# A change to a kernel

A Trainium2 kernel in raw Bass. Each change is traced through the code before it is run; then its result is given, and at the end why.

## The inputs

The reference program's inputs, by name, type and shape:

~~~text
L0_attn_x: float32 [8, 512, 256]
L0_attn_Wq: float32 [256, 256]
L0_attn_bq: float32 [256]
L0_attn_Wk: float32 [256, 256]
L0_attn_bk: float32 [256]
L0_attn_Wv: float32 [256, 256]
L0_attn_bv: float32 [256]
L0_attn_Wo: float32 [256, 256]
L0_attn_bo: float32 [256]
L0_ffn_w_gate: float32 [704, 256]
L0_ffn_w_up: float32 [704, 256]
L0_ffn_w_down: float32 [256, 704]
L1_attn_W_qkvz: float32 [256, 4096]
L1_attn_W_ba: float32 [256, 16]
L1_attn_conv_w: float32 [3072, 1, 4]
L1_attn_dt_bias: float32 [8]
L1_attn_A_log: float32 [8]
L1_attn_norm_weight: float32 [128]
L1_attn_W_out: float32 [1024, 256]
L1_ffn_fast_b: float32 [16, 16]
L1_ffn_w_fc: float32 [1024, 256]
L1_ffn_w_proj: float32 [256, 1024]
L1_ffn_u: float32 [1024, 16]
L1_ffn_v: float32 [16, 256]
L1_ffn_gate: float32 []
~~~

## The kernel

This version passes the check below. Parts that the changes do not touch are left out, as marked.

~~~python
from contextlib import ExitStack
import concourse.bass as bass
from concourse import mybir
from concourse.bass import ds
F32 = mybir.dt.float32
F32R = mybir.dt.float32r
I32 = mybir.dt.int32
BF16 = mybir.dt.bfloat16
ACT = mybir.ActivationFunctionType
ALU = mybir.AluOpType
AX = mybir.AxisListType
P = 128
B, N, D = 8, 512, 256
TPS = N // P
NT = B * TPS
DC = D // P
EPS_LN = 1e-5
BIG = 1e30
def row_to_all(v):
    return v.partition_broadcast(P)
def flat(ap):
    return ap.rearrange("p a b -> p (a b)")
class Stage:
    def __init__(self, nc, ctx, sems, name):
        self.nc, self.ctx, self.sems, self.name = nc, ctx, sems, name
    def sb(self, name, shape, dt=F32):
        return self.ctx.enter_context(self.nc.sbuf_tensor(f"{self.name}_{name}", shape, dt))
    def bank(self, name):
        return self.ctx.enter_context(self.nc.psum_tensor(f"{self.name}_{name}", [P, 512], F32))
    def sem(self, name):
        handle = self.nc.alloc_semaphore(name=f"{self.name}_{name}")
        self.sems.append(handle)
        return handle
# ... lines 34 to 37 left out
def attention(nc, sems, x, X, C, Wq, bq, Wk, bk, Wv, bv, Wo, bo):
    H = 16
    DK = D // H
    HS = 32
    GH = P // HS
# ... lines 43 to 49 stand in the diff
    AUG = DK
    RQ = 6
    RP = 4
    LAG = 2
    PAIRS = UNITS // 2
    HALF = P // 2
    with ExitStack() as ctx:
        st = Stage(nc, ctx, sems, "at")
        sb, bank, sem = st.sb, st.bank, st.sem
        ident = C["ident"]
        wq, wk = sb("wq", [P, DC, D]), sb("wk", [P, DC, D])
        wv, wo = sb("wv", [P, DC, D]), sb("wo", [P, DC, D])
        bqc, bkc, bqs = sb("bqc", [P, DC]), sb("bkc", [P, DC]), sb("bqs", [P, DC])
# ... lines 63 to 69 stand in the diff
        QS, KS = [sb(f"QS{i}", [P, W]) for i in range(2)], [sb(f"KS{i}", [P, W]) for i in range(2)]
        Vp = [sb(f"Vp{i}", [P, TPS, H, HS]) for i in range(2)]
        nm = [sb(f"nm{i}", [P, TPS, P]) for i in range(2)]
        PT = [sb(f"PT{i}", [P, GH, W]) for i in range(RP)]
# ... lines 74 to 76 left out
        OT = [sb(f"OT{i}", [P, DC, W]) for i in range(2)]
# ... lines 78 to 81 left out
        x_in = [sem(f"x_in{b}") for b in range(B)]
        w_in, b_in, o_in = sem("w_in"), sem("b_in"), sem("o_in")
        zero_done, const_step, id_done, iota_done = sem("zero_done"), sem("const_step"), sem("id_done"), sem("iota_done")
        m16_step, bias_step, ln_step, decay_done, qk_init = sem("m16_step"), sem("bias_step"), sem("ln_step"), sem("decay_done"), sem("qk_init")
        q_in, k_in = [sem(f"q_in{i}") for i in range(RQ)], [sem(f"k_in{i}") for i in range(RQ)]
        sum_out, rs_in, rs_out, rc_in = ([sem(f"{n}{i}") for i in range(2)] for n in ("sum_out", "rs_in", "rs_out", "rc_in"))
# ... lines 88 to 97 stand in the diff
        def at(s):
            return divmod(s, TPS)
        def has(u):
            return 0 <= u < UNITS
        def seq(b):
            return 0 <= b < B
        def ge(eng, s, n):
            if n > 0:
                eng.wait_ge(s, n)
        first, last = -4 * TPS, (UNITS + 3) * TPS
# ... lines 108 to 111 left out
        def set_of(s, i):
            return ring[(4 * (s - first) + i) % 3]
        with nc.Block() as block:
            @block.sync
            def _(sp):
# ... lines 117 to 127 left out
                sp.wait_ge(qk_init, 2 * RQ)
                for s in range(first, last):
                    u, k = at(s)
                    v = u + 3
                    if k == 1 and has(v) and v % 2 == 0:
# ... lines 133 to 139 stand in the diff
                            sp.wait_ge(ks_done, w + 1)
                            for j in range(GH):
                                o = i * HALF + j * DK
                                sp.dma_start(KT[lane(v + i)][j * HS:j * HS + DK, :], KS[w % 2][o:o + DK, :]).then_inc(k_in[lane(v + i)], 16)
# ... lines 144 to 166 left out
            def _(pool):
# ... lines 168 to 176 left out
                nc.gpsimd.affine_select(out=ident[:, :], in_=ident[:, :], compare_op=ALU.not_equal, fill=1.0,
                                        base=0, pattern=[[-1, P]], channel_multiplier=1).then_inc(id_done, 1)
# ... lines 179 to 181 left out
                nc.gpsimd.affine_select(out=maskb[:, :], in_=maskb[:, :], compare_op=ALU.is_ge, fill=-BIG,
                                        base=0, pattern=[[-1, P]], channel_multiplier=1).then_inc(id_done, 1)
                pool.wait_ge(id_done, 2)
                nc.gpsimd.tensor_copy(identb[:, :], ident[:, :]).then_inc(id_done, 1)
                nc.gpsimd.memset(mhalf[:, :], -0.5)
                for i in range(2):
                    nc.gpsimd.memset(nm[i][:, :, :], 0.0).then_inc(id_done, 1)
# ... lines 189 to 207 stand in the diff
                        ge(pool, y_done, 2 * (b - 1))
                        pool.wait_ge(x_in[b - 1], 16)
                        nc.gpsimd.tensor_tensor(xb[:, :, :], X[:, (b - 1) * TPS:b * TPS, :],
                                                bo_row[:, :].unsqueeze(1).broadcast_to([P, TPS, D]), ALU.add).then_inc(xb_done, 1)
                    if g == 2 and k == 1 and seq(b - 1):
                        pool.wait_ge(mv_done, b * TPS)
                        nc.gpsimd.tensor_scalar(rstd[:, :], mv[:, :, 1], EPS_LN, 1.0, ALU.add, ALU.mult).then_inc(eps_done, 1)
                        pool.wait_ge(eps_done, b)
                        nc.gpsimd.tensor_tensor(rstd[:, :], rstd[:, :], mhalf[:, :], ALU.pow).then_inc(rstd_done, 1)
# ... lines 217 to 225 stand in the diff
                for s in range(first, last):
                    u, k = at(s)
# ... lines 228 to 237 stand in the diff
                        if first_of_pair:
                            w, c = v // 2, v // 2 % DC
                            act.wait_ge(pq_mm, w + 1)
                            if w >= 2:
                                act.wait_ge(q_in[lane(v - 4)], 16 * GH * turn(v - 4))
# ... lines 243 to 250 left out
                    if k == 1 and has(u - 1):
# ... lines 252 to 256 left out
                        nc.scalar.copy(Ob[i1][:, :], psO[:, :]).then_inc(ob_done, 1)
                    if k == 3 and g == 0 and seq(b + 1):
                        act.wait_ge(xt_mm, 2 * (b + 1) + 1)
                        nc.scalar.copy(xT[:, 0, :], psM[:, :]).then_inc(xt_act, 1)
# ... lines 261 to 267 stand in the diff
                nc.vector.tensor_scalar(m16[:, :], m16i[:, :], float(AUG), None, ALU.is_equal).then_inc(m16_step, 1)
                dve.wait_ge(m16_step, 3)
# ... lines 270 to 288 stand in the diff
                        nc.vector.reciprocal(RS[w % 2][:, :], RS[w % 2][:, :]).then_inc(ri_done, 1)
                    if k == 2 and has(u - 2) and u % 2 == 1:
                        w = (u - 3) // 2
                        bw, cw = divmod(w, DC)
                        dve.wait_ge(rc_in[w % 2], 16 * 2 * GH * (w // 2 + 1))
# ... lines 294 to 351 left out
            def _(pe):
# ... lines 353 to 367 left out
                def project_out(bb, h):
                    for i in range(2):
                        t = 2 * h + i
                        for c in range(DC):
                            last_ = nc.tensor.matmul(psM[:, i * D:(i + 1) * D], OT[bb % 2][:, c, t * P:(t + 1) * P], wo[:, c, :],
                                                     start=c == 0, stop=c == DC - 1)
                    last_.then_inc(wo_mm, 1)
                for s in range(first, last):
                    u, k = at(s)
                    b, g = divmod(u, NG)
                    if has(u):
                        n = W - k * P
                        if k == 0:
# ... lines 381 to 394 stand in the diff
                        b3, c3 = divmod(v // 2, DC)
                        pe.wait_ge(xt_act, b3 + 1)
                        pe.wait_ge(xt_dve, b3 + 1)
                        ge(pe, v_done, 2 * min((u + 1) // NG + 1, B))
# ... lines 399 to 401 left out
                        for c in range(DC):
                            last_ = nc.tensor.matmul(psM[:, :], wq[:, c, c3 * P:(c3 + 1) * P], xT[:, c, :], start=c == 0, stop=c == DC - 1)
# ... lines 404 to 418 left out
                    if 0 <= s - LAG < SLOTS:
                        u1, k1 = at(s - LAG)
                        n = W - k1 * P
# ... lines 422 to 430 stand in the diff
                        last_.then_inc(pv_mm, 1)
                    v = u + 2
                    if has(v):
                        n = (k + 1) * P
                        if k == 0:
                            pe.wait_ge(q_in[lane(v)], 16 * GH * turn(v))
                            pe.wait_ge(k_in[lane(v)], 16 * GH * turn(v))
                        for p in range(2):
# ... lines 439 to 445 stand in the diff
                                                 start=True, stop=False)
                        for p in range(2):
                            for i in range(2):
                                last_ = nc.tensor.matmul(set_of(s, 2 + p)[:, i, k * P:n], identb[:, :], maskb[:, :], start=False, stop=True)
                            last_.then_inc(s_mm, 1)
                    if first_of_pair:
                        pe.wait_ge(qs_done, (u + 3) // 2 + 1)
                        for c in range(DC):
                            last_ = nc.tensor.matmul(psM[:, :], wk[:, c, c3 * P:(c3 + 1) * P], xT[:, c, :], start=c == 0, stop=c == DC - 1)
# ... lines 455 to 474 left out
    I = w_gate.shape[0]
# ... lines 476 to 487 left out
        sb, bank, sem = st.sb, st.bank, st.sem
        ident = C["ident"]
# ... lines 490 to 512 left out
        xg_ready, xq_ready, xt_mm, xt_out = sem("xg_ready"), sem("xq_ready"), sem("xt_mm"), sem("xt_out")
# ... lines 514 to 517 left out
        LAG = 2
# ... lines 519 to 759 left out
def delta_rule(nc, sems, X, C, W_qkvz, W_ba, conv_w, dt_bias, A_log, norm_weight, W_out):
    H, DK, CK = 8, P, 64
    CPT = P // CK
    NCH = N // CK
    CONVK = conv_w.shape[2]
    LEVELS = 6
    W = TPS * P
    HP = H // 2
    EPS = 1e-6
    G_, EG_, KF_, BETA_ = range(4)
    with ExitStack() as ctx:
        st = Stage(nc, ctx, sems, "gd")
        sb, bank, sem = st.sb, st.bank, st.sem
        ident = C["ident"]
# ... lines 774 to 778 left out
        nw_row = sb("nw_row", [P, DK])
        tab = sb("tab", [P, 4, NT, H])
# ... lines 781 to 791 stand in the diff
        gates = nc.dram_tensor("gates", (NT * H, P), F32, kind="Internal").ap()
        glast = nc.dram_tensor("glast", (NT * H, CPT), F32, kind="Internal").ap()
        bk = [[bank(f"bk{e}{i}") for i in range(4)] for e in E2]
        c_in, cst, mstep = sem("c_in"), sem("cst"), sem("mask_step")
        gxs, gxt_mm, gxt_out, ba_mm, ba_out = (sem(n) for n in ("gxs", "gxt_mm", "gxt_out", "ba_mm", "ba_out"))
        gchain, gact, gpe, gdve, gates_out, egl_in = (sem(n) for n in ("gate_dve", "gate_act", "gate_pe", "gate_rows",
                                                                       "gates_out", "egl_in"))
        with ExitStack() as tmp:
# ... lines 800 to 806 left out
            with nc.Block() as block:
# ... lines 808 to 823 left out
                @block.gpsimd
# ... lines 825 to 832 stand in the diff
                        act.wait_ge(gxt_mm, b * DC)
                        nc.scalar.copy(xs[:, :, :], X[:, ds(b * TPS, TPS), :]).then_inc(gxs, 1)
                        act.wait_ge(gxt_mm, b * DC + 1)
                        nc.scalar.copy(xT[:, 0, :], bk[0][0][:, :]).then_inc(gxt_out, 1)
# ... lines 837 to 852 left out
                def _(dve):
                    dve.wait_ge(cst, 4)
                    step = [0]
                    def mask(ins):
# ... lines 857 to 867 stand in the diff
                        for src, dst in ((ii, mU[l]), (jj, mL[l] if l < LEVELS - 1 else None)):
                            if dst is not None:
                                mask(nc.vector.tensor_scalar(m2[:, :], src[:, :], l, 1, ALU.logical_shift_right, ALU.bitwise_and))
                                mask(nc.vector.tensor_tensor(dst[:, :], m1[:, :], m2[:, :], ALU.mult))
# ... lines 872 to 940 left out
        K_, Q_, V_ = range(3)
        CV = (1, 0, 2)
        WCOL = (1, 0, 3, 2)
        PK, PQ_, PZ, PV = range(1, 5)
# ... lines 945 to 951 stand in the diff
        Y = [[sb(f"Y{e}{j}", [P, W]) for j in range(3)] for e in E2]
        TH = two("TH", [P, W])
        PQ = two("PQ", [P, TPS, CPT, 2, CK])
        kT, vT = two("kT", [P, W]), two("vT", [P, W])
        zth, zz = two("zth", [P, W]), two("zz", [P, TPS, DK])
# ... lines 957 to 964 stand in the diff
        y = sb("y", [P, TPS, D])
        stats, mv, rstd = sb("stats", [P, TPS, 6]), sb("mv", [P, TPS, 2]), sb("rstd", [P, TPS])
        def two_sems(*names):
            return [[sem(f"{n}{e}") for e in E2] for n in names]
# ... lines 969 to 979 left out
        xs_ready, xt_mm, xt_out, op_mm, y_done, st_done, mv_done, eps_done, rstd_done, ln_done = (
            sem(n) for n in ("xs_ready", "xt_mm", "xt_out", "op_mm", "y_done", "st_done", "mv_done", "eps_done", "rstd_done", "ln_done"))
        def cols(ap):
            return ap.unsqueeze(2).broadcast_to([P, TPS, P])
        def q_view(pq):
# ... lines 985 to 998 stand in the diff
                    body(b, b * HP + hp, hp * 2, (b, hp * 2 + 2), False)
# ... lines 1000 to 1007 left out
        with nc.Block() as block:
            @block.sync
            def _(sp):
                with sp.Fori(0, B) as b:
                    with sp.Fori(0, HP) as hp:
                        it = b * HP + hp
                        for e in E2:
                            h = hp * 2 + e
                            sp.wait_ge(proj_mm[e], it * 4)
# ... lines 1017 to 1024 stand in the diff
                    for e in E2:
                        pool.wait_ge(conv_done[e], it * 3)
# ... lines 1027 to 1039 stand in the diff
                        pool.nop(nofuse=True)
                        nc.gpsimd.tensor_copy(tk[e][:, :, :], tab[:, :, ds(b * TPS, TPS), ds(h0 + e, 1)].rearrange("p f t a -> p f (t a)"))
# ... lines 1042 to 1104 left out
            def _(act):
# ... lines 1106 to 1150 left out
                def pair(b, it, h0, nxt, last):
                    if last and nxt:
                        load_x(nxt[0])
                    for l in range(1, LEVELS):
                        if l == XT_LEVEL and last and nxt:
# ... lines 1156 to 1169 stand in the diff
                            nc.scalar.activation(KE[e][:, t, :], O[e][:, t, :], ACT.Square, accum_out=ms[:, e, t:t + 1]).then_inc(ms_done[e], 1)
                    for n in range(NCH):
                        t, c = n // CPT, n % CPT
                        q0 = (1 - c) * CK
# ... lines 1174 to 1197 left out
            def _(dve):
# ... lines 1199 to 1220 left out
                def front(it, done, heads, residual, after):
# ... lines 1222 to 1230 left out
                    for e in E2:
                        dve.wait_ge(ssk_done[e], it + 1)
                        dve.wait_ge(ms_done[e], it * TPS)
                        nc.vector.tensor_tensor(KK[e][:, :, :], tiles(bk[e][0]), cols(tk[e][:, KF_, :]), ALU.mult)
                        nc.vector.tensor_tensor(KE[e][:, :, :], tiles(bk[e][0]), cols(tk[e][:, EG_, :]), ALU.mult).then_inc(kk_done[e], 1)
                    dve.wait_ge(rk_done, it + 1)
                    for e in E2:
# ... lines 1238 to 1244 stand in the diff
                        dve.wait_ge(zth_done[e], it + 1)
                        nc.vector.scalar_tensor_tensor(flat(zz[e][:, :, :]), zth[e][:, :], 1.0, bk[e][2][:, :], ALU.add,
                                                       ALU.mult).then_inc(zz_done[e], 1)
                    for e in E2:
                        dve.wait_ge(nt_done[e], it + 1)
                        dve.wait_ge(ui_done[e], it + 1)
                        dve.nop(nofuse=True)
# ... lines 1252 to 1262 stand in the diff
                def pair(b, it, h0, nxt, last):
                    for l in range(1, LEVELS):
                        if l == XT_LEVEL and last and nxt:
                            x_out(nxt[0])
# ... lines 1267 to 1275 stand in the diff
                        if l == TV_LEVEL - 1:
                            for e in E2:
                                dve.wait_ge(tr_mm[e], it * 3 + 3)
                                nc.vector.tensor_tensor(VV[e][:, :, :], tiles(bk[e][2]), cols(rkinv[:, e, :]), ALU.mult).then_inc(vv_done[e], 1)
# ... lines 1280 to 1348 left out
            def _(pe):
# ... lines 1350 to 1355 left out
                def project(it, j, e, k):
                    if j == 0 and k == 0:
                        pe.wait_ge(w_in[e], it * 16 + 16)
                    ins = nc.tensor.matmul(bk[e][(0, 1, 2, 2)[j]][:, :], wh[e][:, k, WCOL[j] * DK:(WCOL[j] + 1) * DK], xT[:, k, :],
# ... lines 1360 to 1362 left out
                def transposes(it, j):
                    for e in E2:
                        pe.wait_ge(silu_done[e], it * 3 + j + 1)
                        for t in range(TPS):
                            src = q_tile(PQ[e], t) if j == Q_ else (kT if j == K_ else vT)[e][:, t * P:(t + 1) * P]
                            last = nc.tensor.transpose(bk[e][j][:, t * P:(t + 1) * P], src, ident[:, :])
                        last.then_inc(tr_mm[e], 1)
                def front(it, before):
                    transposes(it, K_)
# ... lines 1372 to 1380 stand in the diff
                        pe.wait_ge(ht_out[e], it)
                        for t in range(TPS):
                            for k in range(DC):
                                last = nc.tensor.matmul(bk[e][2][:, t * P:(t + 1) * P], xT[:, k, t * P:(t + 1) * P],
                                                        wh[e][:, k, 3 * DK:4 * DK], start=k == 0, stop=k == DC - 1)
                        last.then_inc(proj_mm[e], 1)
# ... lines 1387 to 1404 stand in the diff
                        for k in range(DC):
                            project(it, 3, e, k)
                def pair(b, it, h0, nxt, last):
                    for l in range(1, LEVELS):
                        if l == TV_LEVEL:
                            transposes(it, V_)
                        if l == XT_LEVEL and last and nxt:
                            for e in E2:
                                pe.wait_ge(vv_done[e], it + 1)
# ... lines 1414 to 1456 stand in the diff
                        r = slice(c * CK, (c + 1) * CK)
                        for e in E2:
                            if n == 0:
                                pe.wait_ge(kc_done[e], it + 1)
# ... lines 1461 to 1465 left out
                        for e in E2:
                            pe.wait_ge(w_done[e], it * NCH + n + 1)
                            pe.wait_ge(o1_done[e], it * NCH + n + 1)
                            nc.tensor.matmul(bk[e][3][:, DK:2 * DK], KK[e][r, t, :], V2[e][r, t, :], start=True, stop=True).then_inc(ds_mm[e], 1)
                        if c == CPT - 1:
# ... lines 1471 to 1481 stand in the diff
                        for e in E2:
                            pe.wait_ge(h_done[e], it + 1)
                            for t in range(TPS):
                                ins = nc.tensor.transpose(bk[e][2][:, t * P:(t + 1) * P], O[e][:, t, :], ident[:, :])
                            ins.then_inc(ht_mm[e], 1)
                        if last:
                            for e in E2:
                                pe.wait_ge(ht_out[e], it + 1)
                            for t in range(TPS):
                                for h in range(H):
                                    ins = nc.tensor.matmul(bk[t // 2][2][:, t % 2 * D:(t % 2 + 1) * D], hT[:, h, t * P:(t + 1) * P],
# ... lines 1493 to 1514 left out
    W = TPS * P
    with ExitStack() as ctx:
        st = Stage(nc, ctx, sems, "tf")
        sb, bank, sem = st.sb, st.bank, st.sem
        ident = C["ident"]
# ... lines 1520 to 1549 left out
        w_in, cst = sem("w_in"), sem("cst")
# ... lines 1551 to 1553 left out
        xg_ready, xt_mm, xt_out, xhi_done, xlo_done, t2_mm, t2_out, t2_hi, t2_done = (
            sem(n) for n in ("xg_ready", "xt_mm", "xt_out", "xhi_done", "xlo_done", "t2_mm", "t2_out", "t2_hi", "t2_done"))
# ... lines 1556 to 1754 left out
def build(nc, a, out, stages="ABCD"):
    sems = []
    with ExitStack() as ctx:
        X = ctx.enter_context(nc.sbuf_tensor("X", [P, NT, D], F32))
        C = {"ident": ctx.enter_context(nc.sbuf_tensor("ident", [P, P], F32))}
# ... lines 1760 to 1797 left out
~~~

## The check

Each version is built for the chip and then run in the instruction-level simulator with its race detector on. The run must end, and the outputs must be finite and agree with the reference within bounds. A version can fail by a data race, a semaphore race, a deadlock, NaN or inf, wrong values, a read of memory that it has not written, or a refusal by the build. The simulator fills memory that was never written with NaN and refuses most reads of bytes that still belong to an earlier tile. The race detector takes semaphore waits and drains, with what follows from them, as order. Queue order serves between TensorE's matmuls and transposes, except in the row-tile case below; on another engine it does not order a compute instruction's write after an earlier compute instruction's read, whatever the distance. It also counts as data races, when nothing orders them, two engines on one PSUM bank and 32-partition quadrant, reads included; two matmuls from different row tiles of one tiling mode into one bank and quadrant; and two Pool instructions in which different Q7 cores both read or both write the same 16 partitions, the cores being counted from each operand's start partition. A wait on an engine's compute instruction covers its earlier compute instructions. Most reads of SBUF or PSUM bytes last written under another tensor's name are refused, padding included.

## Change 1, to the kernel above

~~~diff
--- before.py
+++ after.py
@@ -43,7 +43,7 @@
     NG = H // GH
     SCALE = 1.0 / DK ** 0.5
     DECAY = 0.25
-    TOP = 3e38
+    LOW = -3e38
     W = TPS * P
     UNITS = B * NG
     SLOTS = UNITS * TPS
@@ -63,7 +63,7 @@
         bv_row, bo_row = sb("bv_row", [P, D]), sb("bo_row", [P, D])
         pid, m16i, m16, keep = sb("pid", [P, 1], I32), sb("m16i", [P, 1], I32), sb("m16", [P, 1]), sb("keep", [P, 1])
         identb, maskb = sb("identb", [P, P], BF16), sb("maskb", [P, P], BF16)
-        delta, dm = sb("delta", [P, W], I32), sb("dm", [P, W])
+        delta, ld, dm = sb("delta", [P, W], I32), sb("ld", [P, W]), sb("dm", [P, W])
         xT = sb("xT", [P, DC, W])
         QT = [sb(f"QT{i}", [P, W]) for i in range(RQ)]
         KT = [sb(f"KT{i}", [P, W]) for i in range(RQ)]
@@ -88,10 +88,10 @@
         oc_in = [[sem(f"oc_in{i}{j}") for j in range(2)] for i in range(2)]
         sums = nc.dram_tensor("sums", (2, 2 * GH, W), F32, kind="Internal").ap()
         inverse = nc.dram_tensor("inverse", (2, 2 * GH, W), F32, kind="Internal").ap()
-        (pq_mm, pk_mm, xt_mm, v_mm, wo_mm, nt_mm, s_mm, st_mm, pv_mm) = (
-            sem(n) for n in ("pq_mm", "pk_mm", "xt_mm", "v_mm", "wo_mm", "nt_mm", "s_mm", "st_mm", "pv_mm"))
-        (qs_done, ks_done, xt_act, xt_dve, v_done, max_done, q2_done, exp_done, pm_dve, pm_pool, ob_done, ri_done, ot_done) = (
-            sem(n) for n in ("qs_done", "ks_done", "xt_act", "xt_dve", "v_done", "max_done", "q2_done", "exp_done", "pm_dve",
+        (pq_mm, pk_mm, xt_mm, v_mm, wo_mm, nt_mm, s_mm, sta_mm, stb_mm, pv_mm) = (
+            sem(n) for n in ("pq_mm", "pk_mm", "xt_mm", "v_mm", "wo_mm", "nt_mm", "s_mm", "sta_mm", "stb_mm", "pv_mm"))
+        (qs_done, ks_done, xt_act, xt_dve, v_done, max_done, q2_done, add_done, expa_done, expb_done, sel_pool, pm_pool, ob_done, ri_done, ot_done) = (
+            sem(n) for n in ("qs_done", "ks_done", "xt_act", "xt_dve", "v_done", "max_done", "q2_done", "add_done", "expa_done", "expb_done", "sel_pool",
                              "pm_pool", "ob_done", "ri_done", "ot_done"))
         xb_done, y_done, st_done, mv_done, eps_done, rstd_done, ln_done = (
             sem(n) for n in ("xb_done", "y_done", "st_done", "mv_done", "eps_done", "rstd_done", "ln_done"))
@@ -133,7 +133,7 @@
                         w = v // 2
                         for i in range(2):
                             sp.wait_ge(qs_done, w + 1)
-                            ge(sp, st_mm, 2 * TPS * (v + i - RQ + 1))
+                            ge(sp, sta_mm, TPS * (v + i - RQ + 1))
                             for j in range(GH):
                                 o = i * HALF + j * DK
                                 sp.dma_start(QT[lane(v + i)][j * HS:j * HS + DK, :], QS[w % 2][o:o + DK, :]).then_inc(q_in[lane(v + i)], 16)
@@ -189,19 +189,23 @@
                 for i in range(2):
                     after(nc.gpsimd.memset(Vp[i][:, :, :, :], 0.0))
                     nc.gpsimd.memset(Vp[i][:, :, :, AUG:AUG + 1], 1.0).then_inc(id_done, 1)
-                pool.wait_ge(ln_step, 3)
+                pool.wait_ge(ln_step, 4)
                 nc.gpsimd.affine_select(out=dm[:, :], in_=dm[:, :], compare_op=ALU.is_ge, fill=0.0,
                                         base=0, pattern=[[1, W]], channel_multiplier=-1).then_inc(decay_done, 1)
-                pool.wait_ge(decay_done, 1)
+                nc.gpsimd.affine_select(out=ld[:, :], in_=ld[:, :], compare_op=ALU.is_ge, fill=LOW,
+                                        base=0, pattern=[[1, W]], channel_multiplier=-1).then_inc(decay_done, 1)
+                pool.wait_ge(decay_done, 2)
                 for s in range(first, last):
                     u, k = at(s)
                     b, g = divmod(u, NG)
-                    if has(u) and k < TPS - 1:
+                    if has(u):
                         n = W - k * P
-                        h0 = 2 if k == 0 else 0
-                        pool.wait_ge(exp_done, 2 * s + 2)
-                        nc.gpsimd.tensor_tensor(PT[s % RP][:, h0:GH, P:n], PT[s % RP][:, h0:GH, P:n],
-                                                dm[:, P:n].unsqueeze(1).broadcast_to([P, GH - h0, n - P]), ALU.mult).then_inc(pm_pool, 1)
+                        pool.wait_ge(expb_done, s + 1)
+                        nc.gpsimd.affine_select(out=PT[s % RP][:, 2:GH, 0:P], in_=PT[s % RP][:, 2:GH, 0:P], compare_op=ALU.is_ge, fill=0.0,
+                                                base=0, pattern=[[0, 2], [1, P]], channel_multiplier=-1).then_inc(sel_pool, 1)
+                        pool.wait_ge(sel_pool, s + 1)
+                        nc.gpsimd.tensor_tensor(PT[s % RP][:, 2:GH, 0:n], PT[s % RP][:, 2:GH, 0:n],
+                                                dm[:, 0:n].unsqueeze(1).broadcast_to([P, 2, n]), ALU.mult).then_inc(pm_pool, 1)
                     if g == 0 and k == 0 and seq(b - 1):
                         if b == 1:
                             pool.wait_ge(o_in, 4 * 16)
@@ -217,9 +221,11 @@
             @block.scalar
             def _(act):
                 act.wait_ge(ln_step, 1)
-                nc.scalar.activation(dm[:, :], dm[:, :], ACT.Ln).then_inc(ln_step, 1)
+                nc.scalar.activation(ld[:, :], ld[:, :], ACT.Ln).then_inc(ln_step, 1)
                 act.wait_ge(ln_step, 2)
-                nc.scalar.activation(dm[:, :], dm[:, :], ACT.Exp, scale=-DECAY).then_inc(ln_step, 1)
+                nc.scalar.mul(ld[:, :], ld[:, :], -DECAY).then_inc(ln_step, 1)
+                act.wait_ge(ln_step, 3)
+                nc.scalar.activation(dm[:, :], ld[:, :], ACT.Exp).then_inc(ln_step, 1)
                 act.wait_ge(b_in, 2 * 16)
                 nc.scalar.mul(bqs[:, :], bqc[:, :], SCALE).then_inc(bias_step, 1)
                 act.wait_ge(bias_step, 1)
@@ -228,10 +234,11 @@
                     b, g = divmod(u, NG)
                     if has(u):
                         n = W - k * P
-                        for p in range(2):
-                            act.wait_ge(st_mm, 2 * s + p + 1)
-                            ge(act, pv_mm, s - RP + 1)
-                            nc.scalar.activation(PT[s % RP][:, 2 * p:2 * p + 2, 0:n], set_of(s, p)[:, :, 0:n], ACT.Exp).then_inc(exp_done, 1)
+                        act.wait_ge(stb_mm, s + 1)
+                        ge(act, pv_mm, s - RP + 1)
+                        nc.scalar.activation(PT[s % RP][:, 2:GH, 0:n], set_of(s, 0)[:, :, 0:n], ACT.Exp).then_inc(expb_done, 1)
+                        act.wait_ge(add_done, s + 1)
+                        nc.scalar.activation(PT[s % RP][:, 0:2, 0:n], PT[s % RP][:, 0:2, 0:n], ACT.Exp).then_inc(expa_done, 1)
                     if k == 0:
                         v = u + 3
                         first_of_pair = has(v) and v % 2 == 0
@@ -261,7 +268,7 @@
             @block.vector
             def _(dve):
                 dve.wait_ge(iota_done, 2)
-                nc.vector.tensor_scalar(dm[:, :], delta[:, :], 1.0, None, ALU.max).then_inc(ln_step, 1)
+                nc.vector.tensor_scalar(ld[:, :], delta[:, :], 1.0, None, ALU.max).then_inc(ln_step, 1)
                 nc.vector.tensor_scalar(m16i[:, :], pid[:, :], HS - 1, None, ALU.bitwise_and).then_inc(m16_step, 1)
                 dve.wait_ge(m16_step, 1)
                 nc.vector.tensor_scalar(keep[:, :], m16i[:, :], float(AUG), None, ALU.is_lt).then_inc(m16_step, 1)
@@ -270,19 +277,17 @@
                 dve.wait_ge(zero_done, RQ)
                 for i in range(RQ):
                     nc.vector.tensor_scalar(KT[i][:, :], KT[i][:, :], m16[:, 0:1], None, ALU.subtract).then_inc(qk_init, 1)
-                dve.wait_ge(decay_done, 1)
+                dve.wait_ge(decay_done, 2)
                 dve.wait_ge(id_done, 7)
                 for s in range(first, last):
                     u, k = at(s)
                     b, g = divmod(u, NG)
                     if has(u):
                         n = W - k * P
-                        dve.wait_ge(exp_done, 2 * s + 2)
-                        nc.vector.scalar_tensor_tensor(PT[s % RP][:, :, 0:P], PT[s % RP][:, :, 0:P], TOP, dm[:, 0:P].unsqueeze(1).broadcast_to([P, GH, P]),
-                                                       ALU.min, ALU.mult).then_inc(pm_dve, 1)
-                        if k == 0:
-                            nc.vector.tensor_tensor(PT[s % RP][:, 0:2, P:n], PT[s % RP][:, 0:2, P:n],
-                                                    dm[:, P:n].unsqueeze(1).broadcast_to([P, 2, n - P]), ALU.mult).then_inc(pm_dve, 1)
+                        dve.wait_ge(sta_mm, s + 1)
+                        ge(dve, pv_mm, s - RP + 1)
+                        nc.vector.tensor_tensor(PT[s % RP][:, 0:2, 0:n], set_of(s, 1)[:, :, 0:n],
+                                                ld[:, 0:n].unsqueeze(1).broadcast_to([P, 2, n]), ALU.add).then_inc(add_done, 1)
                     if k == 3 and has(u - 1) and u % 2 == 0:
                         w = (u - 2) // 2
                         dve.wait_ge(rs_in[w % 2], 16 * (w // 2 + 1))
@@ -381,14 +386,16 @@
                             pe.wait_ge(q2_done, u + 1)
                         for p in range(2):
                             if p == 0:
-                                ge(pe, exp_done, 2 * s)
+                                ge(pe, add_done, s)
                             else:
                                 ge(pe, max_done, min(2 * (s + 7) + 1, 2 * SLOTS))
+                                ge(pe, expb_done, s - 1)
                             for i in range(2):
-                                r = slice((2 * p + i) * HS, (2 * p + i + 1) * HS)
+                                j = 2 * (1 - p) + i
+                                r = slice(j * HS, (j + 1) * HS)
                                 last_ = nc.tensor.matmul(set_of(s, p)[:, i, 0:n], KT[lane(u)][r, k * P:(k + 1) * P], QT[lane(u)][r, k * P:W],
                                                          start=True, stop=True)
-                            last_.then_inc(st_mm, 1)
+                            last_.then_inc(stb_mm if p == 0 else sta_mm, 1)
                     v = u + 3
                     first_of_pair = k == 0 and has(v) and v % 2 == 0
                     if first_of_pair:
@@ -422,9 +429,8 @@
                         if k1 == 0:
                             pe.wait_ge(v_done, 2 * (u1 // NG + 1))
                             ge(pe, ob_done, u1)
-                        pe.wait_ge(pm_dve, u1 * (TPS + 1) + k1 + 2)
-                        if k1 < TPS - 1:
-                            pe.wait_ge(pm_pool, u1 * (TPS - 1) + k1 + 1)
+                        pe.wait_ge(expa_done, s - LAG + 1)
+                        pe.wait_ge(pm_pool, s - LAG + 1)
                         for j in range(GH):
                             last_ = nc.tensor.matmul(psO[j * HS:(j + 1) * HS, k1 * P:W], Vp[u1 // NG % 2][:, k1, u1 % NG * GH + j, :],
                                                      PT[(s - LAG) % RP][:, j, 0:n], start=k1 == 0, stop=k1 == TPS - 1)
@@ -439,7 +445,7 @@
                             if p == 0:
                                 ge(pe, max_done, 2 * (s + 8))
                             else:
-                                ge(pe, exp_done, min(2 * s + 1, 2 * SLOTS))
+                                ge(pe, expb_done, min(s + 1, SLOTS))
                             for i in range(2):
                                 r = slice((2 * p + i) * HS, (2 * p + i + 1) * HS)
                                 nc.tensor.matmul(set_of(s, 2 + p)[:, i, 0:n], QT[lane(v)][r, k * P:(k + 1) * P], KT[lane(v)][r, 0:n],
@@ -781,11 +787,11 @@
         egl_row = sb("egl_row", [P, NT * H * CPT])
         HALF = NT * H // P
         ones = sb("ones", [P, CK])
-        maskc, identc = sb("maskc", [P, CK]), sb("identc", [P, CK])
-        jj, ii, jx = sb("jj", [P, CK], I32), sb("ii", [P, CK], I32), sb("jx", [P, CK], I32)
-        m1, m2 = sb("m1", [P, CK], I32), sb("m2", [P, CK], I32)
-        mU = [sb(f"mU{l}", [P, CK], I32) for l in range(LEVELS)]
-        mL = [sb(f"mL{l}", [P, CK], I32) for l in range(LEVELS - 1)]
+        maskc = sb("maskc", [P, P])
+        jj, ii, jx = sb("jj", [P, P], I32), sb("ii", [P, P], I32), sb("jx", [P, P], I32)
+        m1, m2 = sb("m1", [P, P], I32), sb("m2", [P, P], I32)
+        mU = [sb(f"mU{l}", [P, P], I32) for l in range(LEVELS)]
+        mL = [sb(f"mL{l}", [P, P], I32) for l in range(LEVELS - 1)]
         xs = sb("xs", [P, TPS, D])
         xT = sb("xT", [P, DC, W])
         mhalf = sb("mhalf", [P, 2 * TPS])
@@ -825,8 +831,14 @@
                 def _(pool):
                     nc.gpsimd.memset(ones[:, :], 1.0).then_inc(cst, 1)
                     nc.gpsimd.memset(mhalf[:, :], -0.5).then_inc(cst, 1)
-                    nc.gpsimd.iota(jj[:, :], pattern=[[0, CK]], base=0, channel_multiplier=1).then_inc(cst, 1)
-                    nc.gpsimd.iota(ii[:, :], pattern=[[1, CK]], base=0, channel_multiplier=0).then_inc(cst, 1)
+                    nc.gpsimd.iota(jj[:, :], pattern=[[0, P]], base=0, channel_multiplier=1).then_inc(cst, 1)
+                    nc.gpsimd.iota(ii[:, :], pattern=[[1, P]], base=0, channel_multiplier=0).then_inc(cst, 1)
+                    nc.gpsimd.memset(maskc[:, :], 0.0).then_inc(cst, 1)
+                    pool.wait_ge(cst, 5)
+                    nc.gpsimd.affine_select(out=maskc[:, :], in_=maskc[:, :], compare_op=ALU.is_ge, fill=-BIG,
+                                            base=0, pattern=[[1, P]], channel_multiplier=-1).then_inc(cst, 1)
+                    pool.wait_ge(cst, 6)
+                    nc.gpsimd.memset(maskc[0:CK, CK:P], -BIG).then_inc(cst, 1)
                 @block.scalar
                 def _(act):
                     with act.Fori(0, B) as b:
@@ -857,11 +869,7 @@
                         step[0] += 1
                         ins.then_inc(mstep, 1)
                         dve.wait_ge(mstep, step[0])
-                    mask(nc.vector.tensor_scalar(jj[:, :], jj[:, :], CK - 1, None, ALU.bitwise_and))
                     mask(nc.vector.tensor_tensor(jx[:, :], jj[:, :], ii[:, :], ALU.bitwise_xor))
-                    mask(nc.vector.tensor_scalar(identc[:, :], jx[:, :], 0, None, ALU.is_equal))
-                    mask(nc.vector.tensor_tensor(m1[:, :], ii[:, :], jj[:, :], ALU.is_lt))
-                    mask(nc.vector.tensor_scalar(maskc[:, :], m1[:, :], -BIG, None, ALU.mult))
                     for l in range(LEVELS):
                         mask(nc.vector.tensor_scalar(m1[:, :], jx[:, :], l, None, ALU.logical_shift_right))
                         mask(nc.vector.tensor_scalar(m1[:, :], m1[:, :], 1, None, ALU.is_equal))
@@ -945,7 +953,7 @@
         def two(name, shape, dt=F32):
             return [sb(f"{name}{e}", shape, dt) for e in E2]
         wh = two("wh", [P, DC, 4 * DK])
-        gb = two("gb", [P, TPS, CK])
+        gb = two("gb", [P, TPS, P])
         tk = two("tk", [P, 4, TPS])
         cwh = two("cwh", [P, 3, CONVK])
         eglh = two("eglh", [P, NCH])
@@ -957,8 +965,8 @@
         ssk, ssq, rk, rq, cc, cneg, rkinv, ra, fac, ms, t8 = (
             sb(n, [P, 2, TPS]) for n in ("ssk", "ssq", "rk", "rq", "cc", "cneg", "rkinv", "ra", "fac", "ms", "t8"))
         KK, KE, VV = two("KK", [P, TPS, DK]), two("KE", [P, TPS, DK]), two("VV", [P, TPS, DK])
-        NTm, AT = two("NT", [P, TPS, CK]), two("AT", [P, TPS, CK])
-        U, L, ZS = two("U", [P, TPS, CK]), two("L", [P, TPS, CK]), two("ZS", [P, TPS, CK])
+        NTm, AT = two("NT", [P, TPS, P]), two("AT", [P, TPS, P])
+        U, L, ZS = two("U", [P, TPS, P]), two("L", [P, TPS, P]), two("ZS", [P, TPS, P])
         V2, O = two("V2", [P, TPS, DK]), two("O", [P, TPS, DK])
         S = two("S", [P, DK])
         hT = sb("hT", [P, H, W])
@@ -985,14 +993,13 @@
             return flat(pq[:, :, :, :, :].rearrange("p t c s n -> p (t c) (s n)")).rearrange("p (t m) -> p t m", t=TPS)[:, :, CK:CK + P]
         def q_tile(pq, t):
             return flat(pq[:, t, :, :, :].rearrange("p c s n -> p (c s) n"))[:, CK:CK + P]
+        def kc_view(pq):
+            v = flat(pq[:, :, :, :, :].rearrange("p t c s n -> p (t c) (s n)")).rearrange("p (t s n) -> p t s n", t=TPS, n=CK)
+            return v[:, :, 0:2 * CPT:2 * CPT - 1, :]
         def tiles(b_):
             return b_[:, :].rearrange("p (t n) -> p t n", t=TPS)
-        def chunks(b_):
-            return b_[:, 0:TPS * CK].rearrange("p (t n) -> p t n", t=TPS)
-        def rows(c):
-            return slice(c * CK, (c + 1) * CK)
         def wide(m):
-            return m[:, :].unsqueeze(1).broadcast_to([P, TPS, CK])
+            return m[:, :].unsqueeze(1).broadcast_to([P, TPS, P])
         def pairs(eng, body):
             with eng.Fori(0, B - 1) as b:
                 with eng.Fori(0, HP - 1) as hp:
@@ -1017,8 +1024,7 @@
                             sp.dma_start(wh[e][:, :, :], Wq4[:, :, ds(h * 4 * DK, 4 * DK)]).then_inc(w_in[e], 16)
                             sp.wait_ge(at_done[e], it)
                             src = gates4[ds(b, 1), ds(h, 1), :, :].rearrange("a c t n -> (a c t) n")
-                            for c in range(CPT):
-                                sp.dma_start(gb[e][rows(c), :, :], src[:, rows(c)].partition_broadcast(CK)).then_inc(gb_in[e], 16)
+                            sp.dma_start(gb[e][:, :, :], src.partition_broadcast(P)).then_inc(gb_in[e], 16)
             @block.gpsimd
             def _(pool):
                 def prepare(b, it, h0):
@@ -1027,13 +1033,13 @@
                         pool.nop(nofuse=True)
                         nc.gpsimd.tensor_copy(cwh[e][:, :, :], cw[:, :, ds(h0 + e, 1), :].rearrange("p j a k -> p j (a k)")).then_inc(cwh_ready[e], 1)
                     for e in E2:
-                        pool.wait_ge(gb_in[e], it * CPT * 16 + CPT * 16)
+                        pool.wait_ge(gb_in[e], it * 16 + 16)
                         nc.gpsimd.tensor_tensor(gb[e][:, :, :], gb[e][:, :, :], wide(maskc), ALU.add).then_inc(gbm_done[e], 1)
                     for e in E2:
                         pool.wait_ge(vk_mm[e], it * 2)
                         pool.nop(nofuse=True)
-                        nc.gpsimd.tensor_copy(U[e][:, :, :], wide(identc))
-                        nc.gpsimd.tensor_copy(L[e][:, :, :], wide(identc)).then_inc(ui_done[e], 1)
+                        nc.gpsimd.tensor_copy(U[e][:, :, :], wide(ident))
+                        nc.gpsimd.tensor_copy(L[e][:, :, :], wide(ident)).then_inc(ui_done[e], 1)
                     for e in E2:
                         pool.wait_ge(s_done[e], it * NCH)
                         pool.wait_ge(o_done[e], it * TPS)
@@ -1156,14 +1162,13 @@
                             x_out(nxt[0])
                         for e in E2:
                             act.wait_ge(z_mm[e], it * LEVELS + l + 1)
-                            nc.scalar.copy(ZS[e][:, :, :], chunks(bk[e][3])).then_inc(zs_done[e], 1)
+                            nc.scalar.copy(ZS[e][:, :, :], tiles(bk[e][3])).then_inc(zs_done[e], 1)
                         if l == 1:
                             tanh(it, V_)
                     for e in E2:
                         act.wait_ge(vk_mm[e], it * 2 + 2)
-                        for c in range(CPT):
-                            done = nc.scalar.copy(PQ[e][:, :, c, c, :], chunks(bk[e][1 - c]))
-                        done.then_inc(kc_done[e], 1)
+                        nc.scalar.copy(kc_view(PQ[e]),
+                                       bk[e][1][:, :].rearrange("p (t c n) -> p t c n", t=TPS, c=CPT)).then_inc(kc_done[e], 1)
                     def squares(t):
                         for e in E2:
                             act.wait_ge(o_done[e], it * TPS + t + 1)
@@ -1238,7 +1243,7 @@
                         dve.wait_ge(e_done[e], it + 1)
                         dve.wait_ge(gq_mm[e], it * 2 + 1)
                         for t in range(TPS):
-                            last = nc.vector.scalar_tensor_tensor(NTm[e][:, t, :], bk[e][3][:, t * CK:(t + 1) * CK], cneg[:, e, t:t + 1],
+                            last = nc.vector.scalar_tensor_tensor(NTm[e][:, t, :], bk[e][3][:, t * P:(t + 1) * P], cneg[:, e, t:t + 1],
                                                                   gb[e][:, t, :], ALU.mult, ALU.mult)
                         last.then_inc(nt_done[e], 1)
                     for e in E2:
@@ -1252,11 +1257,11 @@
                         nc.vector.copy_predicated(U[e][:, :, :], wide(mU[0]), NTm[e][:, :, :])
                         dve.wait_ge(z_mm[e], it * LEVELS + 1)
                         dve.nop(nofuse=True)
-                        nc.vector.copy_predicated(L[e][:, :, :], wide(mL[0]), chunks(bk[e][3])).then_inc(u_done[e], 1)
+                        nc.vector.copy_predicated(L[e][:, :, :], wide(mL[0]), tiles(bk[e][3])).then_inc(u_done[e], 1)
                     after()
                     for e in E2:
                         dve.wait_ge(gq_mm[e], it * 2 + 2)
-                        nc.vector.tensor_tensor(AT[e][:, :, :], chunks(bk[e][1]), gb[e][:, :, :], ALU.mult).then_inc(at_done[e], 1)
+                        nc.vector.tensor_tensor(AT[e][:, :, :], tiles(bk[e][1]), gb[e][:, :, :], ALU.mult).then_inc(at_done[e], 1)
                     for s in range(1, CONVK):
                         for e in E2:
                             tap(it, V_, e, s)
@@ -1267,9 +1272,9 @@
                         for e in E2:
                             dve.wait_ge(y_mm[e], it * (LEVELS - 1) + l)
                             dve.nop(nofuse=True)
-                            ins = nc.vector.copy_predicated(U[e][:, :, :], wide(mU[l]), chunks(bk[e][0]))
+                            ins = nc.vector.copy_predicated(U[e][:, :, :], wide(mU[l]), tiles(bk[e][0]))
                             if l < LEVELS - 1:
-                                ins = nc.vector.copy_predicated(L[e][:, :, :], wide(mL[l]), chunks(bk[e][1]))
+                                ins = nc.vector.copy_predicated(L[e][:, :, :], wide(mL[l]), tiles(bk[e][1]))
                             ins.then_inc(u_done[e], 1)
                         if l == 1:
                             silu(it, V_)
@@ -1372,9 +1377,8 @@
                     for e in E2:
                         pe.wait_ge(s_done[e], it * NCH)
                         for t in range(TPS):
-                            for c in range(CPT):
-                                k_c = kT[e][:, t * P + c * CK:t * P + (c + 1) * CK]
-                                last = nc.tensor.matmul(bk[e][3][rows(c), t * CK:(t + 1) * CK], k_c, k_c, start=True, stop=True)
+                            k_t = kT[e][:, t * P:(t + 1) * P]
+                            last = nc.tensor.matmul(bk[e][3][:, t * P:(t + 1) * P], k_t, k_t, start=True, stop=True)
                         last.then_inc(gq_mm[e], 1)
                     before()
                     for e in E2:
@@ -1387,18 +1391,14 @@
                     transposes(it, Q_)
                     for e in E2:
                         pe.wait_ge(nt_done[e], it + 1)
-                        pe.nop(nofuse=True)
                         for t in range(TPS):
-                            for c in range(CPT):
-                                last = nc.tensor.matmul(bk[e][3][rows(c), t * CK:(t + 1) * CK], NTm[e][rows(c), t, :], identc[rows(c), :],
-                                                        start=True, stop=True)
+                            last = nc.tensor.transpose(bk[e][3][:, t * P:(t + 1) * P], NTm[e][:, t, :], ident[:, :])
                         last.then_inc(z_mm[e], 1)
                     for e in E2:
                         pe.wait_ge(ssq_done[e], it + 1)
                         for t in range(TPS):
-                            for c in range(CPT):
-                                last = nc.tensor.matmul(bk[e][1][rows(c), t * CK:(t + 1) * CK], kT[e][:, t * P + c * CK:t * P + (c + 1) * CK],
-                                                        q_tile(PQ[e], t)[:, rows(c)], start=True, stop=True)
+                            last = nc.tensor.matmul(bk[e][1][:, t * P:(t + 1) * P], kT[e][:, t * P:(t + 1) * P], q_tile(PQ[e], t),
+                                                    start=True, stop=True)
                         last.then_inc(gq_mm[e], 1)
                     for e in E2:
                         pe.wait_ge(zz_done[e], it + 1)
@@ -1414,43 +1414,30 @@
                             x_in(nxt[0])
                         for e in E2:
                             pe.wait_ge(u_done[e], it * LEVELS + l)
-                            pe.nop(nofuse=True)
                             for t in range(TPS):
-                                for c in range(CPT):
-                                    ins = nc.tensor.matmul(bk[e][3][rows(c), t * CK:(t + 1) * CK], NTm[e][rows(c), t, :], L[e][rows(c), t, :],
-                                                           start=True, stop=True)
+                                ins = nc.tensor.matmul(bk[e][3][:, t * P:(t + 1) * P], NTm[e][:, t, :], L[e][:, t, :], start=True, stop=True)
                             ins.then_inc(z_mm[e], 1)
                         for e in E2:
                             pe.wait_ge(zs_done[e], it * (LEVELS - 1) + l)
                             if l == 1:
                                 pe.wait_ge(kk_done[e], it + 1)
                                 pe.wait_ge(at_done[e], it + 1)
-                            pe.nop(nofuse=True)
                             for t in range(TPS):
-                                for c in range(CPT):
-                                    ins = nc.tensor.matmul(bk[e][0][rows(c), t * CK:(t + 1) * CK], ZS[e][rows(c), t, :], U[e][rows(c), t, :],
-                                                           start=True, stop=True)
+                                ins = nc.tensor.matmul(bk[e][0][:, t * P:(t + 1) * P], ZS[e][:, t, :], U[e][:, t, :], start=True, stop=True)
                             if l < LEVELS - 1:
                                 for t in range(TPS):
-                                    for c in range(CPT):
-                                        ins = nc.tensor.matmul(bk[e][1][rows(c), t * CK:(t + 1) * CK], U[e][rows(c), t, :], ZS[e][rows(c), t, :],
-                                                               start=True, stop=True)
+                                    ins = nc.tensor.matmul(bk[e][1][:, t * P:(t + 1) * P], U[e][:, t, :], ZS[e][:, t, :], start=True, stop=True)
                             ins.then_inc(y_mm[e], 1)
                     if last and nxt:
                         pe.wait_ge(xt_out, (nxt[0] + 1) * DC)
                     for e in E2:
                         pe.wait_ge(u_done[e], it * LEVELS + LEVELS)
                         pe.wait_ge(vv_done[e], it + 1)
-                        pe.nop(nofuse=True)
                         for t in range(TPS):
-                            for c in range(CPT):
-                                ins = nc.tensor.matmul(bk[e][2][rows(c), t * P:(t + 1) * P], U[e][rows(c), t, :], VV[e][rows(c), t, :],
-                                                       start=True, stop=True)
+                            ins = nc.tensor.matmul(bk[e][2][:, t * P:(t + 1) * P], U[e][:, t, :], VV[e][:, t, :], start=True, stop=True)
                         ins.then_inc(vk_mm[e], 1)
                         for t in range(TPS):
-                            for c in range(CPT):
-                                ins = nc.tensor.matmul(bk[e][1 - c][:, t * CK:(t + 1) * CK], KE[e][rows(c), t, :], U[e][rows(c), t, :],
-                                                       start=True, stop=True)
+                            ins = nc.tensor.matmul(bk[e][1][:, t * P:(t + 1) * P], KE[e][:, t, :], U[e][:, t, :], start=True, stop=True)
                         ins.then_inc(vk_mm[e], 1)
                     for n in range(NCH):
                         t, c = n // CPT, n % CPT
@@ -1471,11 +1458,7 @@
                             for e in E2:
                                 if t >= 1:
                                     pe.wait_ge(o_done[e], it * TPS + t)
-                                    pe.nop(nofuse=True)
-                                for c_ in range(CPT):
-                                    ins = nc.tensor.matmul(bk[e][2][rows(c_), 0:DK], AT[e][rows(c_), t, :], V2[e][rows(c_), t, :],
-                                                           start=True, stop=True)
-                                ins.then_inc(oi_mm[e], 1)
+                                nc.tensor.matmul(bk[e][2][:, 0:DK], AT[e][:, t, :], V2[e][:, t, :], start=True, stop=True).then_inc(oi_mm[e], 1)
                         if nxt:
                             project(it + 1, n // 4, n % 4 // 2, n % 2)
                     def heads_out():
~~~

### Trace

1. The hunks, in order.
- Attention constants: `TOP` becomes `LOW = -3e38`; SBUF `ld` [P, W] is added.
- Semaphores: `st_mm` splits into `sta_mm`/`stb_mm`; `exp_done`, `pm_dve` become `add_done`, `expa_done`, `expb_done`, `sel_pool`.
- SP: QT reuse waits on `sta_mm`.
- Pool: a second select builds `ld`; each slot gets a select and a multiply on heads 2 and 3.
- ACT: Ln, mul, Exp on `ld`/`dm`; `expb` from PSUM, `expa` in place.
- DVE: adds `ld` to heads 0 and 1 from PSUM.
- PE: heads swapped between sets, with new waits for ring reuse and PV.
- Delta rule: masks, `gb`, NT, AT, U, L, ZS grow from 64 to 128 columns; `identc` is dropped; one broadcast DMA replaces two; PE half-tile products become full ones; `kc_view` is new; several PE nops go.

2. Decay tables. DVE writes `ld` (ln_step 1), ACT Ln gives 2, mul gives 3, Exp reads `ld`, writes `dm`, gives 4. Pool waits 4, so both writes follow every ACT access. `decay_done` reaches 2; DVE and Pool wait for 2. For delta at most 1, ln is 0 and weight 1; below the diagonal condition `ld` is -3e38 and `dm` is 0. The values match and the order closes.

3. Can overflow leave inf or NaN? For heads 0 and 1, score plus -3e38 is finite for ordinary scores and Exp gives 0. For heads 2 and 3, Exp precedes masking, so an upper-triangle entry may be inf. The select has pattern `[[0, 2], [1, P]]` with multiplier -1: value i - p, negative entries replaced by 0.0. It replaces rather than multiplies, so the later `dm` zero meets 0. Columns P:n always have query after key, so they need no mask. The old code also let Exp run before its `ALU.min`. Closed for the entries that PV reads.

4. Ring reuse. `set_of` steps four per slot modulo 3, so the former holder of sequence q is q-3.
- 4s (ST p=0) follows 4(s-1)+1, read by the DVE add of s-1: `ge(pe, add_done, s)` is exact.
- 4s+1 follows 4(s-1)+2, scores of slot s+7, p=0: `2 * (s + 7) + 1` is exact.
- 4s+2 follows 4(s-1)+3: `2 * (s + 8)`.
- 4s+3 follows 4s, read by expb of s: `expb_done` s+1.
At s=0 the add wait vanishes; at s=10 the counts are 10, 35, 36 and 11. In the tail no score sets are written, so 4s+1 really follows 4(s-2)+0, whose reader is expb of s-2. The new `ge(pe, expb_done, s - 1)` is exactly that. At SLOTS-1 = 127 it asks for 126. No two engines share a bank unordered here.

5. Heads. For p=0, j is 2, 3 and increments `stb_mm`; for p=1, j is 0, 1 and increments `sta_mm`. ACT writes `2:GH` from set 0; DVE writes `0:2` from set 1. They match. The two matmuls of one set use different row tiles, but index `i` puts them in separate parts of the set, as before; the bank layout of `ring` is in left-out lines.

6. PT. Writers at slot s wait `pv_mm` s-3, which covers PV of s-4, the last reader of that slot of four. expa waits `add_done`; Pool waits expb, then `sel_pool` between its own two instructions. PV at s waits expa and `pm_pool` for slot s-2 (count s-1). expa on ACT also covers the earlier expb. At the last PV, s=129, both counts are 128, all available. The DVE add has one PSUM input and one SBUF input, which is legal; Pool touches only SBUF.

7. QT reuse: unit v+i-6 ends after `TPS * (v + i - 5)` sta increments. Since p=1 is later in PE order, it covers stb. The KT copies follow these waits in SP order.

8. Is there a circular wait? PE at s needs add of s-1, which needs PE's sta of s-1 and an old PV. Score set 1 needs expb of s, which needs stb of s, already issued. ACT's expa at s needs the add at s, which needs sta at s, issued before PE's later waits. PV at s needs Pool on s-2, fed by expb. At k=1 the Ob copy needs PV of the preceding unit's last slot, issued at that same PE slot before the scores. `pk` waits `qs_done`, whose producer follows expa on ACT, reachable without pk. No cycle appears in the printed lines.

9. Delta masks. Pool increments cst through 7; waits 5 and 6 order the memset, select and corner memset of `maskc`. The select masks i<p, including the lower-left block; the memset masks the upper-right. DVE's wait for 4 covers both iotas. With jj in 0..127, cross-chunk jx is 64 or more, and `jx >> l == 1` for l at most 5 never holds there. So U and L stay block diagonal from `ident`, which has an existing writer and name.

10. `gb`. The source is [4, 128], broadcast to [128, 4, 128], with one increment of 16; Pool waits `it * 16 + 16`. Its gate is `at_done` at it, after both DVE readers. The exponent lines are left out; after masking, cross-chunk entries are about -1e30 and exponentiate to 0. Thus NT and AT are zero off the blocks, and full products equal the per-chunk ones.

11. Banks widen from 256 to 512 columns: does anything live in the upper half? bk3's old readers finish before `nt_done` for the transpose, `u_done` and `zs_done` order the levels, and scan use follows `zs_done`. bk0 was wholly read by KK and KE, with `kk_done` awaited at l=1; bk1 by AT, with `at_done` awaited. 4*128 fp32 fills exactly one 2 KiB bank, the matmul limit in the Trainium skill's PSUM page.

12. KC now sits only in bk1. `kc_view` makes four 64-column slots per tile; `0:4:3` picks 0 and 3, precisely PQ's [c][c] places, while `q_tile` holds 1 and 2. Source and destination are both [P, 4, 2, 64]. The write to bk1 follows the last L read through `u_done`, and `kc_done` is awaited at n=0 before bk1 is projected into at n=4.

13. Removed PE nops. They stood before half-row-tile pairs, where a wait could matter to both tiles. Each replaced product is now one full tile with the same semaphore waits ahead, and full-tile instructions keep queue order. oi at n=1 reads both V2 halves after w_done of n=1; for t at least 1 it waits `o_done`. DVE's next read of the bank, by the printed order, comes in left-out lines whose waits are unchanged. The remaining half-tile ds matmuls write bk3, and the next full write there waits `s_done`.

14. Space. Masks: jj, ii, jx, m1, m2 and eleven level masks add 16*256 = 4096 bytes, `maskc` for `maskc`+`identc` adds 0; `gb` adds 2048; ten matrices add 10240. The growth is 16384 bytes. A rough sum of printed delta buffers, with X, is about 175 KiB against about 208; left-out buffers prevent a full total. Attention gains 2 KiB. Three more semaphores is a small growth.

15. Weighing. No step leads to a failure. The riskiest new access is the PE write of set 4s+1 in the tail over a bank ACT may still be reading; `ge(pe, expb_done, s - 1)` closes it. The residual risk is hidden delta lines and space. The forecast is a pass.

Verdict before the run: it passes the check (chance of passing: 85 in 100).

### Result

The version passed the check.

## Why change 1 passed

A near version failed with a data race:

~~~text
PsumBankConflict: PSUM bank conflict (core 0): PE WRITE(at_ring1) and the earlier Activation READ(at_ring1) both use PSUM bank 2, partitions 0-31, and nothing orders them: the earlier instruction is Activation instruction #314 and engine PE is only synchronized with Activation instructions through #313.
Prior Instruction I-2383 : ACT Activation wait:S[at_pv_mm]>=117 out=[dt.float32@at_PT0_set+1024:[[2048, 128], [1, 1024]]] in=[dt.float32@at_ring1_set:[[1024, 128], [1, 1024]], 0, 1, 0] func=ActivationFunctionType.Exp  update:S[at_expb_done]++1
[cut]
~~~

From that version to this one:

~~~diff
--- before.py
+++ after.py
@@ -390,4 +390,5 @@
                             else:
                                 ge(pe, max_done, min(2 * (s + 7) + 1, 2 * SLOTS))
+                                ge(pe, expb_done, s - 1)
                             for i in range(2):
                                 j = 2 * (1 - p) + i
~~~

The place most easily broken is the tail of the attention ring. `set_of` cycles three sets, four positions per slot, but scores need `has(u + 2)`, so they stop after s=119.

At s=122, p=1 sits at position 4*122+1. The two positions one and two ring turns back, 4*121+2 and 4*120+3, are unwritten, so the last user of that set is 4*120+0. ACT reads it for `PT[s % RP][:, 2:GH, 0:n]`.

The `max_done` wait is capped at `2 * SLOTS`, and `add_done` follows DVE only. Before the change, `ge(pe, exp_done, 2 * s)` covered ACT's reads of both sets; splitting the reads between ACT and DVE removed that cover. `ge(pe, expb_done, s - 1)` restores it: at s=122 it asks for 121, which is expb of s=120.

The near version lacks only this line. Its message names an ACT Exp with `at_pv_mm` >=117, hence s=120, output `at_PT0_set`, input `at_ring1_set`; `set_of(120, 0)` gives 544 % 3 = 1. PE had waited at s=121 for `expa_done` 120, which stops one ACT instruction short: "only synchronized with Activation instructions through #313". The PE writer is likely the s=122, p=1 matmul. The one-bank rule is in the message and the Trainium skill's PSUM page.

On a chip. No chip run of this version is shown, and a pass in the simulator leaves that open.

The trace in hindsight. The forecast was right, and step 4 decided it: it found the tail reader and the exact count, as the near version's message confirms.
Step 4 is too broad in "In the tail no score sets are written, so 4s+1 really follows 4(s-2)+0". That holds from s=122. At s=120 the predecessor is 4*119+2 and at s=121 it is 4*119+3, both score sets, covered by `max_done` 255 and 256.
The growth of 16384 bytes in step 14 recounts correctly; its "about 175 KiB" was a guess, and the pass settles that the build finds space. Steps 5, 10 and 13 leaned on left-out lines; the pass settles those doubts for the checker.

To carry over. When the reads of a rotating PSUM ring are split between two engines, recompute the last reader of each reused set in the slots where some writers have stopped, and check that a wait covers that engine's read.
